# Re-laid Q/K scratch with fewer stacking DMAs, plus re-timed first-norm, table-load, x1-save and residual-load steps

A Trainium2 kernel in raw Bass, reviewed for correctness before it was run.

## The reference

~~~python
import numpy as np
import jax
import jax.numpy as jnp
def _softmax(x, axis=-1):
    return jax.nn.softmax(x, axis=axis)
def _gelu(x):
    return jax.nn.gelu(x, approximate=True)
def _silu(x):
    return jax.nn.silu(x)
def _sigmoid(x):
    return jax.nn.sigmoid(x)
def _layernorm(x, axis=-1, eps=1e-05):
    m = jnp.mean(x, axis=axis, keepdims=True)
    v = jnp.var(x, axis=axis, keepdims=True)
    return (x - m) / jnp.sqrt(v + eps)
def _scatter_add(tgt, idx, src, axis=0):
    return tgt.at[idx].add(src)
def _segment_sum(src, seg, n):
    return jax.ops.segment_sum(src, seg, n)
kernel_name = 'mk_cond_seq_d2_seqx_r4_797be2'
def setup_inputs(seed: int=0):
    np.random.seed(seed)
    _w = jnp.asarray
    def _rec_inputs():
        import jax
        import jax.numpy as jnp
        _rk = jax.random.key(seed)
        x = -0.000125 + 0.9999 * jax.random.normal(jax.random.fold_in(_rk, 1), (8, 256, 256), jnp.float32)
        _lenS = 256 - jax.random.randint(jax.random.fold_in(_rk, 7), (8,), 0, max(1, 256 // 4) + 1, jnp.int32)
        _lenS2 = 256 - jax.random.randint(jax.random.fold_in(_rk, 8), (8,), 0, max(1, 256 // 4) + 1, jnp.int32)
        cond_256 = 0.0061147 + 1.02565 * jax.random.normal(jax.random.fold_in(_rk, 11), (8, 64), jnp.float32)
        fside_BxS_0 = -0.00265932 + 1.00408 * jax.random.normal(jax.random.fold_in(_rk, 12), (8, 256), jnp.float32)
        return (x, cond_256, fside_BxS_0)
    x, cond_256, fside_BxS_0 = _rec_inputs()
    def _L0_cond_setup():
        import jax, jax.numpy as jnp
        import numpy as np
        DIM = 256
        BN = 128
        H = 64
        DELTA_SCALE = 0.1
        key = jax.random.key(seed)
        ks = jax.random.split(key, 10)
        B, L = (16, 512)
        def init(k, shape, fan_in):
            bound = 1.0 / np.sqrt(fan_in)
            return jax.random.uniform(k, shape, jnp.float32, -bound, bound)
        return {'x': jax.random.normal(ks[0], (B, L, DIM), jnp.float32), 'h_lang': jax.random.normal(ks[1], (B, H), jnp.float32), 'Wd': init(ks[2], (BN, DIM), DIM), 'bd': init(ks[3], (BN,), DIM), 'Wu': init(ks[4], (DIM, BN), BN), 'bu': init(ks[5], (DIM,), BN), 'Wdd': init(ks[6], (BN * DIM, H), H), 'bdd': init(ks[7], (BN * DIM,), H), 'Wdu': init(ks[8], (DIM * BN, H), H), 'bdu': init(ks[9], (DIM * BN,), H)}
    _L0_cond_all = _L0_cond_setup()
    _L0_cond_in = {k: v for k, v in _L0_cond_all.items() if k in ('Wd', 'bd', 'Wu', 'bu', 'Wdd', 'bdd', 'Wdu', 'bdu')}
    del _L0_cond_all
    def _L1_cond_setup():
        import jax, jax.numpy as jnp
        import numpy as np
        import math
        H = 256
        NH = 16
        DH = H // NH
        EPS = 1e-05
        def _layernorm(x):
            m = jnp.mean(x, axis=-1, keepdims=True)
            v = jnp.mean((x - m) ** 2, axis=-1, keepdims=True)
            return (x - m) / jnp.sqrt(v + EPS)
        def _gelu_tanh(x):
            c = math.sqrt(2.0 / math.pi)
            return 0.5 * x * (1.0 + jnp.tanh(c * (x + 0.044715 * x ** 3)))
        key = jax.random.key(seed)
        ks = jax.random.split(key, 12)
        B, P = (16, 256)
        s = 0.02
        inp = {'x': jax.random.normal(ks[0], (B, P, H), jnp.float32), 't_embd': jax.random.normal(ks[1], (B, 64), jnp.float32), 'c_embd': jax.random.normal(ks[2], (B, H), jnp.float32), 'W_t1': jax.random.normal(ks[3], (H, 64), jnp.float32) * s, 'b_t1': jnp.zeros((H,), jnp.float32), 'W_t2': jax.random.normal(ks[4], (H, H), jnp.float32) * s, 'b_t2': jnp.zeros((H,), jnp.float32), 'W_c': jax.random.normal(ks[5], (6 * H, H), jnp.float32) * s, 'b_c': jnp.zeros((6 * H,), jnp.float32), 'W_qkv': jax.random.normal(ks[6], (3 * H, H), jnp.float32) * s, 'b_qkv': jnp.zeros((3 * H,), jnp.float32), 'W_o': jax.random.normal(ks[7], (H, H), jnp.float32) * s, 'b_o': jnp.zeros((H,), jnp.float32), 'W_f1': jax.random.normal(ks[8], (4 * H, H), jnp.float32) * s, 'b_f1': jnp.zeros((4 * H,), jnp.float32), 'W_f2': jax.random.normal(ks[9], (H, 4 * H), jnp.float32) * s, 'b_f2': jnp.zeros((H,), jnp.float32)}
        return inp
    _L1_cond_all = _L1_cond_setup()
    _L1_cond_in = {k: v for k, v in _L1_cond_all.items() if k in ('W_t1', 'b_t1', 'W_t2', 'b_t2', 'W_c', 'b_c', 'W_qkv', 'b_qkv', 'W_o', 'b_o', 'W_f1', 'b_f1', 'W_f2', 'b_f2')}
    del _L1_cond_all
    return {'x': x, 'cond_256': cond_256, 'fside_BxS_0': fside_BxS_0, 'L0_cond_Wd': _L0_cond_in['Wd'], 'L0_cond_bd': _L0_cond_in['bd'], 'L0_cond_Wu': _L0_cond_in['Wu'], 'L0_cond_bu': _L0_cond_in['bu'], 'L0_cond_Wdd': _L0_cond_in['Wdd'], 'L0_cond_bdd': _L0_cond_in['bdd'], 'L0_cond_Wdu': _L0_cond_in['Wdu'], 'L0_cond_bdu': _L0_cond_in['bdu'], 'L1_cond_W_t1': _L1_cond_in['W_t1'], 'L1_cond_b_t1': _L1_cond_in['b_t1'], 'L1_cond_W_t2': _L1_cond_in['W_t2'], 'L1_cond_b_t2': _L1_cond_in['b_t2'], 'L1_cond_W_c': _L1_cond_in['W_c'], 'L1_cond_b_c': _L1_cond_in['b_c'], 'L1_cond_W_qkv': _L1_cond_in['W_qkv'], 'L1_cond_b_qkv': _L1_cond_in['b_qkv'], 'L1_cond_W_o': _L1_cond_in['W_o'], 'L1_cond_b_o': _L1_cond_in['b_o'], 'L1_cond_W_f1': _L1_cond_in['W_f1'], 'L1_cond_b_f1': _L1_cond_in['b_f1'], 'L1_cond_W_f2': _L1_cond_in['W_f2'], 'L1_cond_b_f2': _L1_cond_in['b_f2']}
def reference(x, cond_256, fside_BxS_0, L0_cond_Wd, L0_cond_bd, L0_cond_Wu, L0_cond_bu, L0_cond_Wdd, L0_cond_bdd, L0_cond_Wdu, L0_cond_bdu, L1_cond_W_t1, L1_cond_b_t1, L1_cond_W_t2, L1_cond_b_t2, L1_cond_W_c, L1_cond_b_c, L1_cond_W_qkv, L1_cond_b_qkv, L1_cond_W_o, L1_cond_b_o, L1_cond_W_f1, L1_cond_b_f1, L1_cond_W_f2, L1_cond_b_f2):
    import jax
    import jax.numpy as jnp
    def _L0_cond_ref(x, h_lang, Wd, bd, Wu, bu, Wdd, bdd, Wdu, bdu):
        import jax, jax.numpy as jnp
        import numpy as np
        DIM = 256
        BN = 128
        H = 64
        DELTA_SCALE = 0.1
        B, L, D = x.shape
        dWd = ((h_lang @ Wdd.T + bdd) * DELTA_SCALE).reshape(B, BN, D)
        dWu = ((h_lang @ Wdu.T + bdu) * DELTA_SCALE).reshape(B, D, BN)
        Wd_b = Wd + dWd
        Wu_b = Wu + dWu
        down = jax.nn.relu(jnp.einsum('bld,bnd->bln', x, Wd_b) + bd)
        up = jnp.einsum('bln,bdn->bld', down, Wu_b) + bu
        return x + up
    def _L1_cond_ref(x, t_embd, c_embd, W_t1, b_t1, W_t2, b_t2, W_c, b_c, W_qkv, b_qkv, W_o, b_o, W_f1, b_f1, W_f2, b_f2):
        import jax, jax.numpy as jnp
        import numpy as np
        import math
        H = 256
        NH = 16
        DH = H // NH
        EPS = 1e-05
        def _layernorm(x):
            m = jnp.mean(x, axis=-1, keepdims=True)
            v = jnp.mean((x - m) ** 2, axis=-1, keepdims=True)
            return (x - m) / jnp.sqrt(v + EPS)
        def _gelu_tanh(x):
            c = math.sqrt(2.0 / math.pi)
            return 0.5 * x * (1.0 + jnp.tanh(c * (x + 0.044715 * x ** 3)))
        B, P, _ = x.shape
        t = jax.nn.silu(t_embd @ W_t1.T + b_t1) @ W_t2.T + b_t2
        cond = jax.nn.silu(t + c_embd) @ W_c.T + b_c
        g1, b1, g2, b2, a1, a2 = jnp.split(cond, 6, axis=-1)
        res1 = x
        h = _layernorm(x) * g1[:, None, :] + b1[:, None, :]
        qkv = h @ W_qkv.T + b_qkv
        q, k, v = jnp.split(qkv, 3, axis=-1)
        q = q.reshape(B, P, NH, DH).transpose(0, 2, 1, 3)
        k = k.reshape(B, P, NH, DH).transpose(0, 2, 1, 3)
        v = v.reshape(B, P, NH, DH).transpose(0, 2, 1, 3)
        scores = jnp.einsum('bhqd,bhkd->bhqk', q, k) / math.sqrt(DH)
        attn = jax.nn.softmax(scores, axis=-1)
        o = jnp.einsum('bhqk,bhkd->bhqd', attn, v)
        o = o.transpose(0, 2, 1, 3).reshape(B, P, H)
        o = o @ W_o.T + b_o
        x = res1 + o * a1[:, None, :]
        res2 = x
        h = _layernorm(x) * g2[:, None, :] + b2[:, None, :]
        h = _gelu_tanh(h @ W_f1.T + b_f1) @ W_f2.T + b_f2
        x = res2 + h * a2[:, None, :]
        return x
    x = _L0_cond_ref(x, cond_256, L0_cond_Wd, L0_cond_bd, L0_cond_Wu, L0_cond_bu, L0_cond_Wdd, L0_cond_bdd, L0_cond_Wdu, L0_cond_bdu)
    x = _L1_cond_ref(x, cond_256, fside_BxS_0, L1_cond_W_t1, L1_cond_b_t1, L1_cond_W_t2, L1_cond_b_t2, L1_cond_W_c, L1_cond_b_c, L1_cond_W_qkv, L1_cond_b_qkv, L1_cond_W_o, L1_cond_b_o, L1_cond_W_f1, L1_cond_b_f1, L1_cond_W_f2, L1_cond_b_f2)
    return x
_drawn_inputs = setup_inputs
def setup_inputs(seed=0):
    import zlib
    import numpy as np
    out = dict(_drawn_inputs(seed))
    spreads = {'L1_cond_b_t1': (0.0, 0.8),
     'L1_cond_b_t2': (0.0, 0.8),
     'L1_cond_b_c': (0.0, 0.635),
     'L1_cond_b_qkv': (0.0, 0.8),
     'L1_cond_b_o': (0.0, 0.457),
     'L1_cond_b_f1': (0.0, 0.8),
     'L1_cond_b_f2': (0.0, 0.436)}
    factors = {'L0_cond_bd': 3.124,
     'L1_cond_W_t1': 8.0,
     'L1_cond_W_t2': 8.0,
     'L1_cond_W_qkv': 8.0,
     'L1_cond_W_o': 7.736,
     'L1_cond_W_f1': 8.0,
     'L1_cond_W_f2': 7.088}
    for name, (base, spread) in spreads.items():
        noise = np.random.default_rng([zlib.crc32(name.encode()), seed]).standard_normal(out[name].shape)
        drawn = base * np.exp(spread * noise) if base else spread * noise
        out[name] = jnp.asarray(drawn.astype(out[name].dtype))
    for name, factor in factors.items():
        out[name] = (out[name] * factor).astype(out[name].dtype)
    return out
~~~

## The kernel before

This version passed the check below.

Parts that the change does not touch are left out, as marked.

~~~python
import concourse.bass as bass
from concourse import mybir
from contextlib import ExitStack
FP32 = mybir.dt.float32
F32R = mybir.dt.float32r
ALU = mybir.AluOpType
ACT = mybir.ActivationFunctionType
AX = mybir.AxisListType
B = 8
P = 256
D = 256
BN = 128
HC = 64
NH, DH = 16, 16
F = 1024
KT = D // 128
TT = P // 128
FT = F // 128
EPS = 1e-5
DELTA_SCALE = 0.1
G, HALF, PP = 2, 2, 4
SET = G * HALF
STK = 3 * DH
MROW = 2 * STK
STACK_DMAS = 3 * HALF
HI_PARTS = ((0, 1, 2), (0, 2, 1))
KH = 2
NCHUNK = 16
CHUNK = 2048
RING = 3
C_BD, C_BT1, C_BT2, C_EMB = 0, 1, 3, 5
C_BC = C_EMB + KT * B
C_BQKV = C_BC + 8 * B
C_BF1 = C_BQKV + 6 * B
C_END = C_BF1 + FT * B
T_G1, T_QB, T_KB, T_VB, T_G2, T_F1 = 0, 2, 4, 6, 8, 10
NPAR = 18
NPAR_A = 6
SM_STEPS = NH // 2 * TT
ST_STEPS = NH
SET_STEPS = ST_STEPS // SET
S_BANKS = 3
B_Q, B_K, B_V = 1, 2, 0
M0, M1 = 3, 4
VAL = 5
X, Y = 6, 7
F1_BANKS = (Y, X, Y, X)
def build(nc, x_tok, x_feat, cols_in, hbd_in, ident_in, base_in, small_w, wc_in, wqkv_in, wf1_in, wdelta_in,
          wf2_in, wo_in, rows_in, bcrow_in, out):
    ctx = ExitStack()
    with ctx:
        def sb(name, shape, dt=FP32):
            return ctx.enter_context(nc.sbuf_tensor(name, shape, dt))
        def sem(name):
            return ctx.enter_context(nc.semaphore(name))
# ... lines 56 to 58 left out
        wf2 = [sb(f"wf2_{p}", [128, FT, D], F32R) for p in ("hi", "lo")]
        k_stack = [sb(f"k_stack{i}", [128, PP, G, P], F32R) for i in range(2)]
        q_stack = [sb(f"q_stack{i}", [128, HALF, PP, G, P], F32R) for i in range(2)]
        ring = sb("ring", [128, RING, CHUNK])
        probs = [ring[:, i, :].rearrange("p (j t q) -> p j t q", j=PP, t=TT) for i in range(2)]
        gelu_f = ring[:, 0, :].rearrange("p (f n) -> p f n", f=FT)
        a2y, h2T_f = [ring[:, 2, i * 512:(i + 1) * 512].rearrange("p (k n) -> p k n", k=KT) for i in (2, 3)]
        x2 = [ring[:, 2, i * 512:(i + 1) * 512].rearrange("p (t n) -> p t n", t=TT) for i in range(2)]
        g_hi = sb("g_hi", [128, FT, P], F32R)
        g_lo = sb("g_lo", [128, FT, P], F32R)
        qk_parts = g_hi[:, :, :].rearrange("p (w h g) n -> p w h g n", w=2, h=2)
        arena = sb("arena", [128, 6656])
        wc = arena[:, 0:3072].rearrange("p (k n) -> p k n", k=KT)
# ... lines 72 to 75 left out
        wf1_f = ring[:, NCHUNK % RING, :].rearrange("p (k n) -> p k n", k=KT)
        def tile(at):
            return arena[:, at:at + 512].rearrange("p (t n) -> p t n", t=2)
        x_in = [tile(0), tile(512)]
        h1T_f = tile(1024)
# ... lines 81 to 115 left out
        bn2 = sb("bn2", [128, TT, 6])
        mv1 = sb("mv1", [128, TT, 2])
        mv2 = sb("mv2", [128, TT, 2])
        ve1 = sb("ve1", [128, TT])
        ve2 = sb("ve2", [128, TT])
        rs1 = sb("rs1", [128, TT])
        rs2 = sb("rs2", [128, TT])
        a_sb = sb("a_sb", [B, 2 * D])
        scrap = sb("scrap", [128, 2])
        PS = ctx.enter_context(nc.psum_tensor("PS", [128, 8, 512], FP32))
        def bank(n):
            return PS[:, n, :]
        qk_scr = nc.dram_tensor("qk_scr", (2, 128, 3, G * P), FP32).ap()
        a_scr = nc.dram_tensor("a_scr", (B, 2 * D), FP32).ap()
        x1_scr = nc.dram_tensor("x1_scr", (B, P, D), FP32).ap()
        (ld_const, ld_small, ld_wc, ld_wqkv, ld_wf1, ld_x, ld_xT, ld_a12, stored, a_saved) = map(sem, (
            "ld_const", "ld_small", "ld_wc", "ld_wqkv", "ld_wf1", "ld_x", "ld_xT", "ld_a12", "stored", "a_saved"))
        (ld_rows, ld_x2, x1_saved, h1T_f_ready, h2T_f_ready) = map(sem, (
            "ld_rows", "ld_x2", "x1_saved", "h1T_f_ready", "h2T_f_ready"))
        ld_ring = [sem(f"ld_ring{i}") for i in range(RING)]
        (delta_done, delta_copied, deltaT_done, delta_ready) = map(sem, (
            "delta_done", "delta_copied", "deltaT_done", "delta_ready"))
        (pe_cond, act_cond, dve_cond, w_hi, w_lo, init_done, pool_init, ones_set) = map(sem, (
            "pe_cond", "act_cond", "dve_cond", "w_hi", "w_lo", "init_done", "pool_init",
            "ones_set"))
        (xb_ready, wd_ready, pa_ready, pt_ready, down_done, relu_ready, up_done, x1_ready, st1_ready, rs1_ready,
         h1_ready, h1tr_done, h1T_hi, h1T_lo, q_done, q_hi, q_lo, k_done, k_hi, k_lo, v_done, v_ready) = map(sem, (
            "xb_ready", "wd_ready", "pa_ready", "pt_ready", "down_done", "relu_ready", "up_done", "x1_ready",
            "st1_ready", "rs1_ready", "h1_ready", "h1tr_done", "h1T_hi", "h1T_lo", "q_done", "q_hi", "q_lo",
            "k_done", "k_hi", "k_lo", "v_done", "v_ready"))
        (q_saved, k_saved, q_stacked, k_stacked, sm_done, sm_read, mtr_done, negmaxT_ready, m_stacked, st_done,
         exp_done, pv_done, o_copied, otr_done, rden_ready, o_ready, ontr_done, oT_hi, oT_lo, wo_done) = map(sem, (
            "q_saved", "k_saved", "q_stacked", "k_stacked", "sm_done", "sm_read", "mtr_done", "negmaxT_ready",
            "m_stacked", "st_done", "exp_done", "pv_done", "o_copied", "otr_done", "rden_ready", "o_ready",
            "ontr_done", "oT_hi", "oT_lo", "wo_done"))
        (abias_ready, x2base_ready, a1o_ready, x2_ready, st2_ready, rs2_ready, h2_ready, x2b_ready, h2tr_done, h2T_hi,
         h2T_lo, f1_done, gelu_done, g_hi_done, g_lo_done, f2_done, a2y_ready, x3_ready, ve1_ready, ve2_ready,
         bns1_ready, bns2_ready) = map(sem, (
            "abias_ready", "x2base_ready", "a1o_ready", "x2_ready", "st2_ready", "rs2_ready", "h2_ready", "x2b_ready",
            "h2tr_done", "h2T_hi", "h2T_lo", "f1_done", "gelu_done", "g_hi_done", "g_lo_done", "f2_done",
            "a2y_ready", "x3_ready", "ve1_ready", "ve2_ready",
# ... lines 157 to 159 left out
        def real(b):
            return not isinstance(b, int) or 0 <= b < B
        def later(b, n=1):
            return not isinstance(b, int) or b >= n
        def one(b):
            return b.unsqueeze(1).to_broadcast([128, TT, D])
        block = ctx.enter_context(nc.Block())
        @block.sync
        def _(sp):
# ... lines 169 to 174 left out
            def load_front(b, par_):
                if later(b):
                    sp.wait_ge(down_done, nth(b, 1, 0))
                sp.dma_start(xT, x_feat[bass.ds(b, 1)].rearrange("o (k p) n -> p (o k) n", p=128)).then_inc(ld_xT, 16)
                if later(b, 2):
                    sp.wait_ge(x1_saved, nth(b - 1, 16, 0))
                    sp.wait_ge(h1_ready, nth(b - 1, 1, 0))
                sp.dma_start(x_in[par_], x_tok[bass.ds(b, 1)].rearrange("o (t p) n -> p (o t) n", p=128))\
                  .then_inc(ld_x, 16)
            def save_x1(b, par_):
                sp.wait_ge(x1_ready, nth(b, 1, 1))
                sp.dma_start(x1_scr[bass.ds(b, 1)].rearrange("o (t p) n -> p (o t) n", p=128), x_in[par_])\
                  .then_inc(x1_saved, 16)
            def store(b, par_):
                sp.wait_ge(x3_ready, nth(b, 1, 1))
                sp.dma_start(out[bass.ds(b, 1)].rearrange("o (t p) n -> p (o t) n", p=128), x2[par_])\
                  .then_inc(stored, 16)
            def load_residual(b, par_):
                if later(b, 2):
                    sp.wait_ge(stored, nth(b - 1, 16, 0))
                if not real(b + 2):
                    sp.wait_ge(x1_saved, nth(b, 16, 16))
                sp.dma_start(x2[par_], x1_scr[bass.ds(b, 1)].rearrange("o (t p) n -> p (o t) n", p=128))\
                  .then_inc(ld_x2, 16)
                sp.dma_start(a12[par_].rearrange("p t n -> p (t n)"),
                             a_scr[bass.ds(b, 1), :].to_broadcast([128, 2 * D])).then_inc(ld_a12, 16)
            def save_qk(b, w, hi, lo, saved, stacked):
                if later(b):
                    sp.wait_ge(stacked, nth(b, STACK_DMAS * 16, 0))
                first, second, last = HI_PARTS[w]
                sp.wait_ge(hi, nth(b, 1, 1))
                sp.dma_start(qk_scr[w, :, first:second + 1:second - first],
                             qk_parts[:, w, 0].rearrange("p g n -> p (g n)").unsqueeze(1)
                             .to_broadcast([128, 2, G * P]).bitcast(FP32)).then_inc(saved, 16)
                sp.wait_ge(lo, nth(b, 1, 1))
                sp.dma_start(qk_scr[w, :, last], qk_parts[:, w, 1].rearrange("p g n -> p (g n)").bitcast(FP32))\
                  .then_inc(saved, 16)
            def stack(b, w, dst, saved, done):
                sp.wait_ge(saved, nth(b, 32, 32))
                for half in range(HALF):
                    at = half * STK
                    to = dst[at:at + STK, half] if w == 0 else dst[at:at + STK]
                    for part in range(3):
                        sp.dma_start(to[part * DH:(part + 1) * DH].rearrange("d j g n -> d j (g n)").bitcast(FP32),
                                     qk_scr[w, half * 64:half * 64 + 64, part].rearrange("(j d) n -> d j n", d=DH))\
                          .then_inc(done, 16)
            def phase1(i, par_):
                if real(i + 2):
                    load_front(i + 2, par_)
                if real(i + 1):
                    save_qk(i + 1, 0, q_hi, q_lo, q_saved, q_stacked)
                if real(i):
                    sp.wait_ge(negmaxT_ready, nth(i, 1, 1))
                    sp.dma_start(q_stack[par_][MROW:MROW + 1].rearrange("o a j g n -> o (a j g) n").bitcast(FP32),
                                 negmaxT[:, :].bitcast(FP32)).then_inc(m_stacked, 16)
                if real(i + 1):
                    save_qk(i + 1, 1, k_hi, k_lo, k_saved, k_stacked)
                    stack(i + 1, 0, q_stack[1 - par_], q_saved, q_stacked)
                    stack(i + 1, 1, k_stack[1 - par_], k_saved, k_stacked)
            def phase2(i, par_):
                if real(i - 2):
# ... lines 236 to 238 left out
                if real(i + 2):
                    save_x1(i + 2, par_)
            sp.dma_start(cols[:, :], cols_in).then_inc(ld_const, 16)
            sp.dma_start(hbd[:, :, :], hbd_in).then_inc(ld_const, 16)
# ... lines 243 to 254 left out
            for n in range(8, NCHUNK):
                load_chunk(n)
                if n == 9:
                    sp.wait_ge(pe_cond, 4)
                    load_front(0, 0)
                if n == 13:
                    load_front(1, 1)
            for n in range(NCHUNK, NCHUNK + 3):
                load_chunk(n)
            sp.wait_ge(dve_cond, 3)
            sp.dma_start(a_scr, a_sb[:, :]).then_inc(a_saved, 16)
            save_x1(0, 0)
            save_x1(1, 1)
            save_qk(0, 0, q_hi, q_lo, q_saved, q_stacked)
            save_qk(0, 1, k_hi, k_lo, k_saved, k_stacked)
            sp.wait_ge(pool_init, 5)
            stack(0, 0, q_stack[0], q_saved, q_stacked)
            stack(0, 1, k_stack[0], k_saved, k_stacked)
            load_front(2, 0)
            save_qk(1, 0, q_hi, q_lo, q_saved, q_stacked)
            save_qk(1, 1, k_hi, k_lo, k_saved, k_stacked)
            stack(1, 0, q_stack[1], q_saved, q_stacked)
            stack(1, 1, k_stack[1], k_saved, k_stacked)
            sp.wait_ge(negmaxT_ready, 1)
            sp.dma_start(q_stack[0][MROW:MROW + 1].rearrange("o a j g n -> o (a j g) n").bitcast(FP32),
                         negmaxT[:, :].bitcast(FP32)).then_inc(m_stacked, 16)
            sp.wait_ge(a_saved, 16)
            sp.wait_ge(w_lo, 4)
            phase2(0, 0)
            phase1(1, 1)
            phase2(1, 1)
            with sp.Fori(2, B - 3, 2) as j:
# ... lines 287 to 294 left out
        def _(pool):
# ... lines 296 to 305 left out
            def residual(b, par_):
                if later(b):
                    pool.wait_ge(x2b_ready, nth(b, 1, 0))
                pool.wait_ge(ld_a12, nth(b, 16, 16))
# ... lines 310 to 312 left out
                pool.wait_ge(abias_ready, nth(b, 2, 1))
                pool.tensor_tensor(x2[par_], x2[par_], one(a1bo), ALU.add).then_inc(x2base_ready, 1)
            def residual_end(b, par_):
                rstd(b, st2_ready, mv2, ve2, ve2_ready, rs2, rs2_ready)
# ... lines 317 to 366 left out
        def _(act):
            def relu(b, at):
                act.wait_ge(down_done, nth(b, 1, 1))
                if isinstance(b, int) and b == 1:
                    act.wait_ge(up_done, 1)
                act.activation(downT, PS[:, at, 0:P], ACT.Relu, bias=cols[:, C_BD:C_BD + 1]).then_inc(relu_ready, 1)
            def tiles(out, at, func, column=None, scale=False):
                for f in range(KT):
                    kw = {} if column is None else {"scale" if scale else "bias": column(f)}
                    last = act.activation(out[:, f, :], PS[:, at, f * P:(f + 1) * P], func, **kw)
                return last
            def h1T_high(b, at):
                act.wait_ge(h1tr_done, nth(b, 1, 1))
                act.wait_ge(pa_ready, nth(b, 1, 1))
                for out_, done in ((h1T[0], h1T_hi), (h1T_f, h1T_f_ready)):
                    tiles(out_, at, ACT.Copy, lambda f: par_a[:, T_G1 + f:T_G1 + f + 1], scale=True).then_inc(done, 1)
            def h2T_high(b, par_):
                act.wait_ge(h2tr_done, nth(b, 1, 1))
                for out_, done in ((h2T[0], h2T_hi), (h2T_f, h2T_f_ready)):
                    tiles(out_, Y, ACT.Copy, lambda f: par_t[par_][:, T_G2 - NPAR_A + f:T_G2 - NPAR_A + f + 1],
                          scale=True).then_inc(done, 1)
            def q_high(b):
                act.wait_ge(q_done, nth(b, 1, 1))
                if later(b):
                    act.wait_ge(q_saved, nth(b, 32, 0))
                tiles(qk_parts[:, 0, 0], B_Q, ACT.Identity, lambda f: par_a[:, T_QB + f:T_QB + f + 1]).then_inc(q_hi, 1)
            def k_high(b):
                act.wait_ge(k_done, nth(b, 1, 1))
                if later(b):
                    act.wait_ge(k_saved, nth(b, 32, 0))
                tiles(qk_parts[:, 1, 0], B_K, ACT.Identity, lambda f: par_a[:, T_KB + f:T_KB + f + 1]).then_inc(k_hi, 1)
            def copy_v(b, par_):
                act.wait_ge(v_done, nth(b, 1, 1))
                for t in range(TT):
                    last = act.activation(v_aug[par_][:, t, :, 0:DH],
                                          PS[:, B_V, t * D:(t + 1) * D].rearrange("p (h n) -> p h n", n=DH), ACT.Copy)
                last.then_inc(v_ready, 1)
            def copy_negmax(i):
                act.wait_ge(mtr_done, nth(i, 1, 1))
                if later(i):
                    act.wait_ge(m_stacked, nth(i, 16, 0))
                act.activation(negmaxT[:, :], PS[0:NH, X, 0:P], ACT.Copy).then_inc(negmaxT_ready, 1)
            def copy_o(i, pair_):
                act.wait_ge(pv_done, nth(i, SET, 2 * pair_ + 2))
                act.activation(o_aug[:, 2 * pair_:2 * pair_ + 2, :].rearrange("p s n -> p (s n)"), bank(VAL), ACT.Copy)\
                   .then_inc(o_copied, 1)
            def table(func):
                act.activation(scrap[:, 1:2], scrap[:, 0:1], func)
            def phase1(i, par_):
                b, a, c = i + 1, i - 1, i - 2
                if real(b):
                    q_high(b)
                if real(a):
                    copy_o(a, 1)
                if real(i):
                    copy_negmax(i)
                if real(b):
                    k_high(b)
                    copy_v(b, 1 - par_)
                if real(c):
                    table(ACT.Gelu_apprx_tanh)
                if real(a):
                    act.wait_ge(ontr_done, nth(a, 1, 1))
                    act.wait_ge(pt_ready, nth(a, 1, 1))
                    tiles(oT[0], M0, ACT.Identity, lambda f: par_t[1 - par_][:, f:f + 1]).then_inc(oT_hi, 1)
                if real(c):
                    for m in range(4):
                        act.wait_ge(f1_done, nth(c, 4, m + 1))
                        for f in range(2):
                            col = T_F1 - NPAR_A + 2 * m + f
                            last = act.activation(gelu_f[:, 2 * m + f, :], PS[:, F1_BANKS[m], f * P:(f + 1) * P],
                                                  ACT.Gelu_apprx_tanh, bias=par_t[par_][:, col:col + 1])
                        last.then_inc(gelu_done, 1)
                    if real(i):
                        table(ACT.Exp)
            def phase2(i, par_):
                a, c = i - 1, i - 2
# ... lines 444 to 449 left out
                for n in range(ST_STEPS):
                    s, j = n // SET_STEPS, n % SET_STEPS
                    act.wait_ge(st_done, nth(i, ST_STEPS, n + 1))
                    if s >= 2 and j == 0:
                        act.wait_ge(pv_done, nth(i, SET, s - 1))
                    act.activation(probs[s % 2][:, j].rearrange("p t q -> p (t q)"), bank(n % S_BANKS), ACT.Exp,
                                   scale=DH ** -0.5).then_inc(exp_done, 1)
                    if n == 0 and real(i + 2):
                        relu(i + 2, X)
                    if n == 3 and real(a):
                        h2T_high(a, 1 - par_)
                    if n == 11:
                        copy_o(i, 0)
                    if n == 12 and real(i + 2):
                        h1T_high(i + 2, X)
            def copy_delta(n):
                act.wait_ge(delta_done, 2 * n + 2)
                if n >= 2:
                    act.wait_ge(deltaT_done, n - 1)
                act.activation(dtmp[:, n % 2, :], bank(n % 2), ACT.Copy).then_inc(delta_copied, 1)
            def weights_high(n, w):
                act.wait_ge(ld_ring[n % RING], 16 * (n // RING + 1))
                size = w[0].shape[1] * w[0].shape[2]
                act.activation(w[0][:, :, :].rearrange("p k n -> p (k n)"), ring[:, n % RING, 0:size], ACT.Copy)\
                   .then_inc(w_hi, 1)
            act.wait_ge(ld_const, 16 * 4)
            act.wait_ge(pe_cond, 1)
            for f in range(KT):
                last = act.activation(s1[:, f, :], PS[:, M1, f * B:(f + 1) * B], ACT.Silu,
                                      bias=cols[:, C_BT1 + f:C_BT1 + f + 1])
            last.then_inc(act_cond, 1)
            act.wait_ge(dve_cond, 1)
            act.activation(s2[:, :, :], z2[:, :, :], ACT.Silu).then_inc(act_cond, 1)
# ... lines 483 to 516 left out
        def _(dve):
            def cut(lo, x, hi):
                return dve.tensor_tensor(lo, x, hi.bitcast(FP32), ALU.subtract)
            def stats(b, x, ready, bn, bn_ready, mv, st_ready):
                dve.wait_ge(ready, nth(b, 1, 1))
                for t in range(TT):
                    last = dve.bn_stats(bn[:, t, :], x[:, t, :])
                last.then_inc(bn_ready, 1)
                dve.wait_ge(init_done, 1)
                dve.wait_ge(bn_ready, nth(b, 1, 1))
                for t in range(TT):
                    last = dve.bn_aggr(mv[:, t, :], bn[:, t, :])
                last.then_inc(st_ready, 1)
            def normalise(b, h, x, mv, rs, rs_ready, h_ready):
                dve.wait_ge(rs_ready, nth(b, 1, 1))
                for t in range(TT):
                    last = dve.tensor_scalar(h[:, t, :], x[:, t, :], mv[:, t, 0:1], rs[:, t:t + 1],
                                             ALU.subtract, ALU.mult)
                last.then_inc(h_ready, 1)
            def low_part(b, hi_ready, lo_ready, lo, hi, at, column, op):
                dve.wait_ge(hi_ready, nth(b, 1, 1))
                for f in range(KT):
                    last = dve.scalar_tensor_tensor(lo[:, f, :], PS[:, at, f * P:(f + 1) * P], column(f),
                                                    hi[:, f, :].bitcast(FP32), op, ALU.subtract)
                last.then_inc(lo_ready, 1)
            def adapter_down(b):
                if later(b):
                    dve.wait_ge(down_done, nth(b, 1, 0))
                dve.tensor_copy(wd_cur, w_ad[:, bass.ds(b, 1), 0:D].rearrange("p o (k n) -> p (o k) n", k=KT))\
                   .then_inc(wd_ready, 1)
            def parameters_a(b):
                if later(b):
                    dve.wait_ge(k_hi, nth(b, 1, 0))
                    dve.wait_ge(k_lo, nth(b, 1, 0))
                dve.tensor_copy(par_a[:, :], par[:, bass.ds(b, 1), 0:NPAR_A].rearrange("p o n -> p (o n)"))\
                   .then_inc(pa_ready, 1)
            def x1_stats(b, par_, at):
                dve.wait_ge(up_done, nth(b, 1, 1))
                dve.wait_ge(xb_ready, nth(b, 1, 1))
                dve.tensor_tensor(x_in[par_], bank(at).rearrange("p (t n) -> p t n", t=TT), x_in[par_], ALU.add)\
                   .then_inc(x1_ready, 1)
                stats(b, x_in[par_], x1_ready, bn1, bns1_ready, mv1, st1_ready)
            def norm1(b, par_):
                if later(b):
                    dve.wait_ge(h1tr_done, nth(b, 1, 0))
                normalise(b, h1, x_in[par_], mv1, rs1, rs1_ready, h1_ready)
            def q_low(b):
                low_part(b, q_hi, q_lo, qk_parts[:, 0, 1], qk_parts[:, 0, 0], B_Q,
                         lambda f: par_a[:, T_QB + f:T_QB + f + 1], ALU.add)
            def k_low(b):
                low_part(b, k_hi, k_lo, qk_parts[:, 1, 1], qk_parts[:, 1, 0], B_K,
                         lambda f: par_a[:, T_KB + f:T_KB + f + 1], ALU.add)
            def o_divided(a, par_):
                dve.wait_ge(otr_done, nth(a, 1, 1))
                o4 = PS[:, M0:M0 + 2, :].rearrange("p t (h n) -> p t h n", n=32)
                dve.reciprocal(rden[:, :, :], o4[:, :, :, DH]).then_inc(rden_ready, 1)
                dve.wait_ge(rden_ready, nth(a, 1, 1))
                for t in range(TT):
                    last = dve.tensor_tensor(o_tok[:, t, :].rearrange("p (h n) -> p h n", n=DH), o4[:, t, :, 0:DH],
                                             rden[:, t, :].unsqueeze(2).to_broadcast([128, NH, DH]), ALU.mult)
                last.then_inc(o_ready, 1)
            def residual(a, par_):
                dve.wait_ge(wo_done, nth(a, 1, 1))
                dve.wait_ge(x2base_ready, nth(a, 1, 1))
                dve.tensor_tensor(h2, bank(M1).rearrange("p (t n) -> p t n", t=TT), one(a12[par_][:, 0, :]), ALU.mult)\
                   .then_inc(a1o_ready, 1)
# ... lines 583 to 590 left out
            def mlp_end(c, par_):
                dve.wait_ge(f2_done, nth(c, 1, 1))
                if later(c):
                    dve.wait_ge(x3_ready, nth(c, 1, 0))
                dve.tensor_tensor(a2y, bank(VAL).rearrange("p (t n) -> p t n", t=TT), one(a12[par_][:, 1, :]), ALU.mult)\
                   .then_inc(a2y_ready, 1)
            def phase1(i, par_):
# ... lines 598 to 600 left out
                if real(a):
                    if later(a, 2):
                        dve.wait_ge(gelu_done, nth(a - 1, 4, 0))
                    dve.tensor_copy(par_t[1 - par_][:, :], par[:, bass.ds(a, 1), NPAR_A:NPAR].rearrange("p o n -> p (o n)"))\
                       .then_inc(pt_ready, 1)
                if real(a):
                    o_divided(a, 1 - par_)
                if real(b):
                    k_low(b)
                if real(a):
                    low_part(a, oT_hi, oT_lo, oT[1], oT[0], M0, lambda f: par_t[1 - par_][:, f:f + 1], ALU.add)
                if real(c):
                    if real(b):
                        dve.wait_ge(q_saved, nth(b, 32, 32))
                    gelu_cut(c, 0)
                if real(a):
                    residual(a, 1 - par_)
                if real(c):
                    gelu_cut(c, 1)
                if real(a):
                    stats(a, x2[1 - par_], x2_ready, bn2, bns2_ready, mv2, st2_ready)
                if real(c):
                    if real(b):
                        dve.wait_ge(k_saved, nth(b, 32, 32))
                    gelu_cut(c, 2)
                if real(a):
                    normalise(a, h2, x2[1 - par_], mv2, rs2, rs2_ready, h2_ready)
                if real(c):
                    gelu_cut(c, 3)
                if real(i + 2):
                    adapter_down(i + 2)
                    parameters_a(i + 2)
            def row_max(b, n):
                s, t, j = n // 4, n // 2 % 2, 2 * (n % 2)
                g, half = s // HALF, s % HALF
                at = half * PP * G + j * G + g
                dve.wait_ge(sm_done, nth(b, SM_STEPS, n + 1))
                dve.tensor_reduce(negmax[:, t, at:at + G + 1:G], bank(M0 + n % 2).rearrange("p (j n) -> p j n", j=2),
                                  AX.X, ALU.max, negate=True).then_inc(sm_read, 1)
            def phase2(i, par_):
                a, c = i - 1, i - 2
                if real(c):
                    mlp_end(c, par_)
                for n in range(SM_STEPS):
                    if real(i + 1):
                        row_max(i + 1, n)
                    if n == 4 and real(i + 2):
                        x1_stats(i + 2, par_, X)
                    if n == 6 and real(i + 2):
                        norm1(i + 2, par_)
            for i in range(2):
                dve.memset(k_stack[i][MROW:MROW + 1].bitcast(FP32), 1.0).then_inc(ones_set, 1)
            dve.wait_ge(ld_const, 16 * 4)
            dve.wait_ge(pe_cond, 2)
            for f in range(KT):
                last = dve.scalar_tensor_tensor(z2[:, f, :], PS[:, VAL, f * B:(f + 1) * B], cols[:, C_BT2 + f:C_BT2 + f + 1],
                                                cols[:, C_EMB + f * B:C_EMB + (f + 1) * B], ALU.add, ALU.add)
            last.then_inc(dve_cond, 1)
            def add_delta(n):
                w = n // 4
                if n == 0:
                    dve.scalar_tensor_tensor(base[:, 0:512], base[:, 512:1024], DELTA_SCALE, base[:, 0:512],
# ... lines 663 to 666 left out
                dve.scalar_tensor_tensor(w_ad[:, :, c0:c0 + 64].rearrange("p b c -> p c b"),
                                         bank(2 + n % 2).rearrange("p (c b) -> p c b", b=B), DELTA_SCALE,
                                         base[:, c0:c0 + 64].unsqueeze(2).to_broadcast([128, 64, B]),
                                         ALU.mult, ALU.add).then_inc(delta_ready, 1)
            def weights_low(n, w):
# ... lines 672 to 693 left out
            parameters_a(0)
            add_delta(2)
            for i in range(2):
                last = dve.memset(v_aug[i][:, :, :, DH:32], 1.0)
            last.then_inc(init_done, 1)
            add_delta(3)
            dve.wait_ge(delta_ready, 4)
            adapter_down(0)
            for n in range(4, NCHUNK // 2):
                add_delta(n)
                if n == 6:
                    adapter_down(1)
            x1_stats(0, 0, X)
            norm1(0, 0)
            x1_stats(1, 1, Y)
            norm1(1, 1)
            q_low(0)
            k_low(0)
            parameters_a(1)
            weights_low(NCHUNK, wf1)
            q_low(1)
            k_low(1)
            dve.wait_ge(pe_cond, 6)
            dve.tensor_tensor(par[:, :, T_F1:T_F1 + FT].rearrange("p b c -> p c b"),
                              PS[:, VAL, 0:FT * B].rearrange("p (c b) -> p c b", b=B),
                              cols[:, C_BF1:C_BF1 + FT * B].rearrange("p (c b) -> p c b", b=B), ALU.add).then_inc(dve_cond, 1)
            weights_low(NCHUNK + 1, wf2)
# ... lines 721 to 737 left out
        def _(pe):
            def three(out, terms, first=True, last=True, **kw):
                n = len(terms)
                for i, (lhs, rhs) in enumerate(terms):
                    for a, c in ((0, 0), (0, 1), (1, 0)):
                        m = pe.matmul(out, lhs[a], rhs[c], start=first and i == 0 and a == c == 0,
                                      stop=last and i == n - 1 and a == 1, **kw)
                return m
            def pair(x, *at):
                return [p[at] for p in x]
            full = slice(None)
            def down(b, at):
                pe.wait_ge(ld_xT, nth(b, 16, 16))
                pe.wait_ge(wd_ready, nth(b, 1, 1))
                for k in range(KT):
                    m = pe.matmul(PS[:, at, 0:P], wd_cur[:, k, :], xT[:, k, :], start=k == 0, stop=k == KT - 1)
                m.then_inc(down_done, 1)
            def up(b, at):
                pe.wait_ge(relu_ready, nth(b, 1, 1))
                for t in range(TT):
                    m = pe.matmul(PS[:, at, t * D:(t + 1) * D], downT[:, t * 128:(t + 1) * 128],
                                  w_ad[:, bass.ds(b, 1), D:2 * D].rearrange("p o n -> p (o n)"), start=True, stop=True)
                m.then_inc(up_done, 1)
            def transpose4(out, x):
# ... lines 762 to 765 left out
                return m
            def h1_transpose(b, at):
                pe.wait_ge(h1_ready, nth(b, 1, 1))
                transpose4(bank(at), h1).then_inc(h1tr_done, 1)
            def h2_transpose(a):
                pe.wait_ge(h2_ready, nth(a, 1, 1))
                transpose4(bank(Y), h2).then_inc(h2tr_done, 1)
            def project_tile(w, at, g):
                c = slice((w * G + g) * 128, (w * G + g + 1) * 128)
                return three(PS[:, at, g * P:(g + 1) * P],
                             [(pair(wqkv, full, k, c), pair(h1T, full, k, full)) for k in range(KT)])
            def project_q():
# ... lines 778 to 824 left out
            def mlp_out(c):
                for k in range(FT):
                    if k % 2 == 0:
                        pe.wait_ge(g_lo_done, nth(c, 4, k // 2 + 1))
                    for t in range(TT):
                        col = slice(t * 128, (t + 1) * 128)
                        m = three(PS[:, VAL, t * D:(t + 1) * D],
                                  [(pair((g_hi, g_lo), full, k, col), pair(wf2, full, k, full))],
                                  first=k == 0 and t == 0, last=k == FT - 1, skip_group_check=True)
                m.then_inc(f2_done, 1)
            def max_step(b, par_, n):
                s, t, j = n // 4, n // 2 % 2, 2 * (n % 2)
                g, half = s // HALF, s % HALF
                if n == 0:
                    pe.wait_ge(q_stacked, nth(b, STACK_DMAS * 16, STACK_DMAS * 16))
                    pe.wait_ge(k_stacked, nth(b, STACK_DMAS * 16, STACK_DMAS * 16))
                if n == 1 and later(b, 2):
                    pe.wait_ge(a1o_ready, nth(b - 2, 1, 1))
                if n >= 2:
                    pe.wait_ge(sm_read, nth(b, SM_STEPS, n - 1))
                for p in range(2):
                    m = pe.matmul(PS[:, M0 + n % 2, p * P:(p + 1) * P],
                                  q_stack[par_][0:MROW, half, j + p, g, t * 128:(t + 1) * 128],
                                  k_stack[par_][0:MROW, j + p, g, :], start=True, stop=True)
                m.then_inc(sm_done, 1)
            def score_step(b, par_, n):
                s, j = n // SET_STEPS, n % SET_STEPS
                g, half = s // HALF, s % HALF
                if n >= S_BANKS:
                    pe.wait_ge(exp_done, nth(b, ST_STEPS, n - S_BANKS + 1))
# ... lines 855 to 942 left out
            def delta_transpose(n):
# ... lines 944 to 949 left out
                m.then_inc(deltaT_done, 1)
            def columns(at, tiles, w, x):
                for c in range(tiles):
                    for k in range(KT):
# ... lines 954 to 1027 left out
def kernel(x, cond_256, fside_BxS_0, L0_cond_Wd, L0_cond_bd, L0_cond_Wu, L0_cond_bu, L0_cond_Wdd, L0_cond_bdd,
# ... lines 1029 to 1071 left out
    args = {k: nc.dram_tensor(k, v.shape, mybir.dt.from_np(v.dtype), kind="ExternalInput").ap()
            for k, v in arrays.items()}
    args["out"] = nc.dram_tensor("out", (B, P, D), FP32, kind="ExternalOutput").ap()
# ... lines 1075 to 1078 left out
~~~

## The change

The Q and K high/low parts go to a DRAM scratch laid out by head group, part and head dimension, so that one DMA per half rebuilds a 48-row stack instead of three. The broadcast save of the high part becomes two plain DMAs, and the semaphore counts follow. The first layernorm of the item two ahead is spread over later row-max steps, its scaled transpose is read earlier on ScalarE, and the Gelu table load and the second x1 save are moved off busy spots. The residual load also waits until the previous item's residual base has been formed.

~~~diff
--- before.py
+++ after.py
@@ -21,10 +21,10 @@
 G, HALF, PP = 2, 2, 4
 SET = G * HALF
 STK = 3 * DH
 MROW = 2 * STK
-STACK_DMAS = 3 * HALF
-HI_PARTS = ((0, 1, 2), (0, 2, 1))
+STACK_DMAS = HALF
+STACK_PARTS = ((0, 1, 2), (0, 2, 1))
 KH = 2
 NCHUNK = 16
 CHUNK = 2048
 RING = 3
@@ -124,9 +124,9 @@
         scrap = sb("scrap", [128, 2])
         PS = ctx.enter_context(nc.psum_tensor("PS", [128, 8, 512], FP32))
         def bank(n):
             return PS[:, n, :]
-        qk_scr = nc.dram_tensor("qk_scr", (2, 128, 3, G * P), FP32).ap()
+        qk_scr = nc.dram_tensor("qk_scr", (2, HALF * PP, 3, DH, G * P), FP32).ap()
         a_scr = nc.dram_tensor("a_scr", (B, 2 * D), FP32).ap()
         x1_scr = nc.dram_tensor("x1_scr", (B, P, D), FP32).ap()
         (ld_const, ld_small, ld_wc, ld_wqkv, ld_wf1, ld_x, ld_xT, ld_a12, stored, a_saved) = map(sem, (
             "ld_const", "ld_small", "ld_wc", "ld_wqkv", "ld_wf1", "ld_x", "ld_xT", "ld_a12", "stored", "a_saved"))
@@ -191,8 +191,10 @@
                   .then_inc(stored, 16)
             def load_residual(b, par_):
                 if later(b, 2):
                     sp.wait_ge(stored, nth(b - 1, 16, 0))
+                if later(b):
+                    sp.wait_ge(x2base_ready, nth(b, 1, 0))
                 if not real(b + 2):
                     sp.wait_ge(x1_saved, nth(b, 16, 16))
                 sp.dma_start(x2[par_], x1_scr[bass.ds(b, 1)].rearrange("o (t p) n -> p (o t) n", p=128))\
                   .then_inc(ld_x2, 16)
@@ -200,25 +202,24 @@
                              a_scr[bass.ds(b, 1), :].to_broadcast([128, 2 * D])).then_inc(ld_a12, 16)
             def save_qk(b, w, hi, lo, saved, stacked):
                 if later(b):
                     sp.wait_ge(stacked, nth(b, STACK_DMAS * 16, 0))
-                first, second, last = HI_PARTS[w]
+                first, second, last = STACK_PARTS[w]
                 sp.wait_ge(hi, nth(b, 1, 1))
-                sp.dma_start(qk_scr[w, :, first:second + 1:second - first],
-                             qk_parts[:, w, 0].rearrange("p g n -> p (g n)").unsqueeze(1)
-                             .to_broadcast([128, 2, G * P]).bitcast(FP32)).then_inc(saved, 16)
+                for part in (first, second):
+                    sp.dma_start(qk_scr[w, :, part], qk_parts[:, w, 0].rearrange("p g n -> p (g n)").bitcast(FP32))\
+                      .then_inc(saved, 16)
                 sp.wait_ge(lo, nth(b, 1, 1))
                 sp.dma_start(qk_scr[w, :, last], qk_parts[:, w, 1].rearrange("p g n -> p (g n)").bitcast(FP32))\
                   .then_inc(saved, 16)
             def stack(b, w, dst, saved, done):
-                sp.wait_ge(saved, nth(b, 32, 32))
+                sp.wait_ge(saved, nth(b, 48, 48))
                 for half in range(HALF):
                     at = half * STK
                     to = dst[at:at + STK, half] if w == 0 else dst[at:at + STK]
-                    for part in range(3):
-                        sp.dma_start(to[part * DH:(part + 1) * DH].rearrange("d j g n -> d j (g n)").bitcast(FP32),
-                                     qk_scr[w, half * 64:half * 64 + 64, part].rearrange("(j d) n -> d j n", d=DH))\
-                          .then_inc(done, 16)
+                    sp.dma_start(to.rearrange("r j g n -> r j (g n)").bitcast(FP32),
+                                 qk_scr[w, half * PP:(half + 1) * PP].rearrange("j part d n -> (part d) j n"))\
+                      .then_inc(done, 16)
             def phase1(i, par_):
                 if real(i + 2):
                     load_front(i + 2, par_)
                 if real(i + 1):
@@ -263,15 +264,15 @@
                 load_chunk(n)
             sp.wait_ge(dve_cond, 3)
             sp.dma_start(a_scr, a_sb[:, :]).then_inc(a_saved, 16)
             save_x1(0, 0)
-            save_x1(1, 1)
             save_qk(0, 0, q_hi, q_lo, q_saved, q_stacked)
             save_qk(0, 1, k_hi, k_lo, k_saved, k_stacked)
             sp.wait_ge(pool_init, 5)
             stack(0, 0, q_stack[0], q_saved, q_stacked)
             stack(0, 1, k_stack[0], k_saved, k_stacked)
             load_front(2, 0)
+            save_x1(1, 1)
             save_qk(1, 0, q_hi, q_lo, q_saved, q_stacked)
             save_qk(1, 1, k_hi, k_lo, k_saved, k_stacked)
             stack(1, 0, q_stack[1], q_saved, q_stacked)
             stack(1, 1, k_stack[1], k_saved, k_stacked)
@@ -387,14 +388,14 @@
                           scale=True).then_inc(done, 1)
             def q_high(b):
                 act.wait_ge(q_done, nth(b, 1, 1))
                 if later(b):
-                    act.wait_ge(q_saved, nth(b, 32, 0))
+                    act.wait_ge(q_saved, nth(b, 48, 0))
                 tiles(qk_parts[:, 0, 0], B_Q, ACT.Identity, lambda f: par_a[:, T_QB + f:T_QB + f + 1]).then_inc(q_hi, 1)
             def k_high(b):
                 act.wait_ge(k_done, nth(b, 1, 1))
                 if later(b):
-                    act.wait_ge(k_saved, nth(b, 32, 0))
+                    act.wait_ge(k_saved, nth(b, 48, 0))
                 tiles(qk_parts[:, 1, 0], B_K, ACT.Identity, lambda f: par_a[:, T_KB + f:T_KB + f + 1]).then_inc(k_hi, 1)
             def copy_v(b, par_):
                 act.wait_ge(v_done, nth(b, 1, 1))
                 for t in range(TT):
@@ -419,13 +420,13 @@
                 if real(a):
                     copy_o(a, 1)
                 if real(i):
                     copy_negmax(i)
+                if real(c):
+                    table(ACT.Gelu_apprx_tanh)
                 if real(b):
                     k_high(b)
                     copy_v(b, 1 - par_)
-                if real(c):
-                    table(ACT.Gelu_apprx_tanh)
                 if real(a):
                     act.wait_ge(ontr_done, nth(a, 1, 1))
                     act.wait_ge(pt_ready, nth(a, 1, 1))
                     tiles(oT[0], M0, ACT.Identity, lambda f: par_t[1 - par_][:, f:f + 1]).then_inc(oT_hi, 1)
@@ -459,9 +460,9 @@
                     if n == 3 and real(a):
                         h2T_high(a, 1 - par_)
                     if n == 11:
                         copy_o(i, 0)
-                    if n == 12 and real(i + 2):
+                    if n == 10 and real(i + 2):
                         h1T_high(i + 2, X)
             def copy_delta(n):
                 act.wait_ge(delta_done, 2 * n + 2)
                 if n >= 2:
@@ -549,13 +550,14 @@
                     dve.wait_ge(k_hi, nth(b, 1, 0))
                     dve.wait_ge(k_lo, nth(b, 1, 0))
                 dve.tensor_copy(par_a[:, :], par[:, bass.ds(b, 1), 0:NPAR_A].rearrange("p o n -> p (o n)"))\
                    .then_inc(pa_ready, 1)
-            def x1_stats(b, par_, at):
+            def x1_sum(b, par_, at):
                 dve.wait_ge(up_done, nth(b, 1, 1))
                 dve.wait_ge(xb_ready, nth(b, 1, 1))
                 dve.tensor_tensor(x_in[par_], bank(at).rearrange("p (t n) -> p t n", t=TT), x_in[par_], ALU.add)\
                    .then_inc(x1_ready, 1)
+            def stats1(b, par_):
                 stats(b, x_in[par_], x1_ready, bn1, bns1_ready, mv1, st1_ready)
             def norm1(b, par_):
                 if later(b):
                     dve.wait_ge(h1tr_done, nth(b, 1, 0))
@@ -610,9 +612,9 @@
                 if real(a):
                     low_part(a, oT_hi, oT_lo, oT[1], oT[0], M0, lambda f: par_t[1 - par_][:, f:f + 1], ALU.add)
                 if real(c):
                     if real(b):
-                        dve.wait_ge(q_saved, nth(b, 32, 32))
+                        dve.wait_ge(q_saved, nth(b, 48, 48))
                     gelu_cut(c, 0)
                 if real(a):
                     residual(a, 1 - par_)
                 if real(c):
@@ -620,9 +622,9 @@
                 if real(a):
                     stats(a, x2[1 - par_], x2_ready, bn2, bns2_ready, mv2, st2_ready)
                 if real(c):
                     if real(b):
-                        dve.wait_ge(k_saved, nth(b, 32, 32))
+                        dve.wait_ge(k_saved, nth(b, 48, 48))
                     gelu_cut(c, 2)
                 if real(a):
                     normalise(a, h2, x2[1 - par_], mv2, rs2, rs2_ready, h2_ready)
                 if real(c):
@@ -643,12 +645,15 @@
                     mlp_end(c, par_)
                 for n in range(SM_STEPS):
                     if real(i + 1):
                         row_max(i + 1, n)
-                    if n == 4 and real(i + 2):
-                        x1_stats(i + 2, par_, X)
-                    if n == 6 and real(i + 2):
-                        norm1(i + 2, par_)
+                    if real(i + 2):
+                        if n == 4:
+                            x1_sum(i + 2, par_, X)
+                        if n == 5:
+                            stats1(i + 2, par_)
+                        if n == 7:
+                            norm1(i + 2, par_)
             for i in range(2):
                 dve.memset(k_stack[i][MROW:MROW + 1].bitcast(FP32), 1.0).then_inc(ones_set, 1)
             dve.wait_ge(ld_const, 16 * 4)
             dve.wait_ge(pe_cond, 2)
@@ -702,11 +707,13 @@
             for n in range(4, NCHUNK // 2):
                 add_delta(n)
                 if n == 6:
                     adapter_down(1)
-            x1_stats(0, 0, X)
+            x1_sum(0, 0, X)
+            stats1(0, 0)
             norm1(0, 0)
-            x1_stats(1, 1, Y)
+            x1_sum(1, 1, Y)
+            stats1(1, 1)
             norm1(1, 1)
             q_low(0)
             k_low(0)
             parameters_a(1)
~~~

## The check

The check is the build for the chip, then a run in the instruction-level simulator with its race detector on. The run must end, and the outputs must be finite and agree with the reference within bounds. The ways it can end:

A. it passes
B. a data race: two accesses to the same memory (SBUF, PSUM or DRAM) that nothing orders, a PSUM bank conflict among them
C. a semaphore race: a wait that different increments can meet, or an increment or clear that is not ordered with a wait and can change what the wait sees
D. deadlock or hang: instructions wait on each other for ever, whether the build finds the cycle, the simulator stops, or the run times out
E. NaN or inf turns up in an output or on the way
F. wrong values: finite, but they differ from the reference by more than the check allows
G. a read of memory that was never written or still holds another tile's data, or an access out of bounds
H. the build refuses the kernel: no space, an operand or instruction that the hardware rules do not allow, or a check of the builder such as low-precision accumulation
I. the chip stops the program with an error

## The review, before the run

**Scratch layout.**
- `qk_scr[w, :, part]` is (8, 16, 512) and receives a (128, 512) source in row order. Partition p = half·64 + j·16 + d therefore lands at [half·4 + j, part, d].
- `stack` reads `"j part d n -> (part d) j n"`. The part stride is 16·512 and the d stride is 512, so the two merge into 48 rows.
- Row part·16 + d, column j receives what the three old DMAs put there. `STACK_PARTS` keeps the old order: Q is hi, hi, lo and K is hi, lo, hi. Every element read has been written.

**DMA shapes.** A (8, 16, 512) destination against a (128, 512) source is new. The passing version already sends `negmaxT[:, :]` (16, 256) into a (1, 16, 256) view on one partition, so strict shape equality is not demanded. A check that only drops unit dimensions would still refuse the new pair. This is a real but small build risk.

**Counts.**
- `saved` rises by 3·16 = 48 per item. `stack` waits for 48(b+1), `q_high` and `k_high` for 48b, and the two DVE waits before `gelu_cut(c, 0)` and `gelu_cut(c, 2)` for 48(b+1).
- `stacked` rises by 2·16 = 32. Its waits use `STACK_DMAS * 16` = 32 in `save_qk` and `max_step`.
- The Trainium skill's DMA page says only the full count means that the data has landed. Every wait here is for a full count.

**Reuse.**
- `qk_scr` is rewritten only after `stacked` reaches 32b.
- `qk_parts` high is rewritten after 48b. The low part follows `q_hi` or `k_hi`, so it is covered too.
- `q_stack[1 - par_]` is overwritten after SP has waited for `negmaxT_ready` of item i. ScalarE produces that after all exps of item i−1, so the old score matmuls have finished.
- The stack destinations, rows 0–47 and 48–95, are disjoint from each other and from row 96.

**`load_residual` wait.** `x2base_ready >= b` needs Pool's `residual(b-1)`, whose loads SP issued one item earlier.
- For b ≥ 2 the wait is already implied. `store(b-2)` needs `mlp_end(b-2)`, and DVE reaches that only after its own `x2base_ready` wait for b−1.
- For b = 1 it needs `residual(0)`, fed by `load_residual(0)`. Nothing in the shown code makes that depend on SP's later work.

**`save_x1(1, 1)` moved.** `load_front(2, 0)` needs only `x1_saved >= 16`, which save 0 alone supplies and which is now unambiguous. `load_front(3)` still waits for 32 with save 2 issued, as before. `load_residual(1)` follows that wait, so `x1_scr[1]` is written before it is read.

**DVE re-timing.** `x1_sum`, `stats1` and `norm1` run after row-max steps 4, 5 and 7. `stats` still waits on `x1_ready`, and `norm1` still waits on `rs1_ready` and on the old transpose. `bn1`, `mv1` and `h1` are reused in the same order. PE's `h1_transpose` must now follow `max_step` 7 instead of 6.

**ScalarE re-timing, the place of least trust.** `h1T_high` now waits for `h1tr_done` after exp 10, ahead of `copy_o(i, 0)` at n = 11.
- At that point 11 exps of the item are done. `score_step(n)` needs n−2, so PE can run through step 13.
- If `h1_transpose` stood behind step 14, or behind a third PV set that waits for `o_copied`, PE and ScalarE would wait on each other for ever.
- The PE loop is left out. Each `max_step(n)` waits for row max n−2, so `h1_ready` arrives before `max_step` 10. A transpose around steps 8 to 10 is the natural place and satisfies both bounds.
- Reading bank X earlier only strengthens the order against its next writer.

**Table load.** `table(ACT.Gelu_apprx_tanh)` now precedes Identity and Copy calls. The skill's ScalarE page says such cheap functions are in every table set, so no value changes. `scrap` is touched only by ScalarE in the shown code.

**Numerics.** Arithmetic and dtypes are unchanged. The bitcasts to FP32 remain.

Chances: A 74, B 4, C 4, D 8, E 1, F 2, G 1, H 5, I 1.

Forecast: A

## The result

The version passed the check.

## An earlier try

An earlier version of this change failed with a semaphore race:

~~~text
SemaphoreRace: SP (I-128) waits for semaphore $112 x1_saved >= 16, which can be met by SP (I-105) (incremented it to 16) and also by SP (I-107) (incremented it to 32): on hardware the wait may pass after either.
~~~

From that version to this one:

~~~diff
--- before.py
+++ after.py
@@ -186,18 +186,20 @@
                 sp.dma_start(x1_scr[bass.ds(b, 1)].rearrange("o (t p) n -> p (o t) n", p=128), x_in[par_])\
                   .then_inc(x1_saved, 16)
             def store(b, par_):
                 sp.wait_ge(x3_ready, nth(b, 1, 1))
                 sp.dma_start(out[bass.ds(b, 1)].rearrange("o (t p) n -> p (o t) n", p=128), x2[par_])\
                   .then_inc(stored, 16)
             def load_residual(b, par_):
                 if later(b, 2):
                     sp.wait_ge(stored, nth(b - 1, 16, 0))
+                if later(b):
+                    sp.wait_ge(x2base_ready, nth(b, 1, 0))
                 if not real(b + 2):
                     sp.wait_ge(x1_saved, nth(b, 16, 16))
                 sp.dma_start(x2[par_], x1_scr[bass.ds(b, 1)].rearrange("o (t p) n -> p (o t) n", p=128))\
                   .then_inc(ld_x2, 16)
                 sp.dma_start(a12[par_].rearrange("p t n -> p (t n)"),
                              a_scr[bass.ds(b, 1), :].to_broadcast([128, 2 * D])).then_inc(ld_a12, 16)
             def save_qk(b, w, hi, lo, saved, stacked):
                 if later(b):
                     sp.wait_ge(stacked, nth(b, STACK_DMAS * 16, 0))
@@ -257,25 +259,25 @@
                     sp.wait_ge(pe_cond, 4)
                     load_front(0, 0)
                 if n == 13:
                     load_front(1, 1)
             for n in range(NCHUNK, NCHUNK + 3):
                 load_chunk(n)
             sp.wait_ge(dve_cond, 3)
             sp.dma_start(a_scr, a_sb[:, :]).then_inc(a_saved, 16)
             save_x1(0, 0)
-            save_x1(1, 1)
             save_qk(0, 0, q_hi, q_lo, q_saved, q_stacked)
             save_qk(0, 1, k_hi, k_lo, k_saved, k_stacked)
             sp.wait_ge(pool_init, 5)
             stack(0, 0, q_stack[0], q_saved, q_stacked)
             stack(0, 1, k_stack[0], k_saved, k_stacked)
             load_front(2, 0)
+            save_x1(1, 1)
             save_qk(1, 0, q_hi, q_lo, q_saved, q_stacked)
             save_qk(1, 1, k_hi, k_lo, k_saved, k_stacked)
             stack(1, 0, q_stack[1], q_saved, q_stacked)
             stack(1, 1, k_stack[1], k_saved, k_stacked)
             sp.wait_ge(negmaxT_ready, 1)
             sp.dma_start(q_stack[0][MROW:MROW + 1].rearrange("o a j g n -> o (a j g) n").bitcast(FP32),
                          negmaxT[:, :].bitcast(FP32)).then_inc(m_stacked, 16)
             sp.wait_ge(a_saved, 16)
             sp.wait_ge(w_lo, 4)
~~~

## Which parts matter

Each of these was run through the same check:

- the change without its part at lines 267 to 391 (from `save_x1(1, 1)`) of the kernel before: failed with a semaphore race ("SemaphoreRace: SP (I-128) waits for semaphore $112 x1_saved >= 16, which can be met by SP (I-105) (incremented it to 16) and also by SP (I-107) (incremented it to 32): on hardware the wait may pass after either.")

## Why

**The save order, which the runs decide.** `load_front(2, 0)` waits for `x1_saved` at `nth(b - 1, 16, 0)`, which is 16. It must mean that item 0's x1 has left `x_in[0]`, because the load then overwrites that tile. In this version only `save_x1(0, 0)` has been issued by then, so only that save can supply the 16.

The earlier try issued `save_x1(1, 1)` first and failed: the wait "can be met by SP (I-105) (incremented it to 16) and also by SP (I-107) (incremented it to 32)". Leaving the move out of the final version gives the same message. By line count that part also takes in the `q_high` wait at 391, but the reported race is on `x1_saved`. The new `x2base_ready` wait stays in that run, so it does not cure this race.

**Why the old order passed before.** No run states this; the following is inferred. The Trainium skill's DMA page says that the number of SDMA engines is the largest divisor, up to 16, common to both patterns' slowest dims. It also says that a semaphore write lands after every earlier write of its own SDMA engine.
- The old `qk_scr[w, :, last]` had 128 rows, hence 16 engines. Waiting for `saved` in `stack` then covered both x1 saves.
- The new `qk_scr[w, :, part]` is (8, 16, 512), hence 8 engines. The same wait says nothing about the other 8, so the x1 saves lose their cover.

**The later trips.** At `load_front(i + 2)`, save i+1 is already issued while the wait asks for saves up to i. One chain in the printed code keeps them apart:
- `stack(i, …)` is issued after save i and has 48 rows on both sides, hence 16 engines.
- `max_step(i, …, 0)` waits for `q_stacked` and `k_stacked`.
- `row_max(i, 4)` precedes `x1_sum(i + 1, …)`, which gives the `x1_ready` that `save_x1(i + 1, …)` awaits.

For i = 1 the chain starts from `save_x1(1, 1)`, which stands before `stack(1, …)`. A source carried with the 3 parts outermost would cut the engines to 3 and break this chain (not run). For i ≥ 2 a second chain stands beside it: `load_front(i + 1, …)` is issued after save i, and its 128-row `ld_xT` load comes before `x1_sum(i + 1, …)` through `down`, `relu` and `up`. For i = 1 `load_front(2, 0)` now stands before `save_x1(1, 1)`, so that second chain is missing.

**Counts.** `save_qk` now adds 48 per item, and all five waits say 48: one in `stack`, two on ScalarE, two on DVE. A DVE wait left at 32 would let `gelu_cut` write `g_hi` while a save still reads `qk_parts` there (not run). `stacked` adds 32 per item, and every wait uses `STACK_DMAS * 16`.

**Layout.** Partition half·64 + j·16 + d lands at [half·4 + j, part, d], and `"j part d n -> (part d) j n"` reads it back as row part·16 + d. `STACK_PARTS` keeps hi, hi, lo for Q and hi, lo, hi for K. The build took the (8, 16, 512) against (128, 512) pair.

**ScalarE order.** `h1T_high` moved to n = 10, ahead of `copy_o(i, 0)`. At that point 11 exps are done, so PE can reach score step 13. The PE loop is left out, but the run ended, so the transpose does not stand behind something that ScalarE still owes.

**Not settled.** No run leaves out the `x2base_ready` wait alone; the earlier try lacked it together with the move. The review argues that it is implied for b ≥ 2, with the code that raises `x3_ready` left out; for b = 1 it orders the first residual loads before the second are issued. Whether the check needs it is not run.

## On a chip

The pass leaves open whether a chip splits these DMAs over 16 engines as the chain from save i to save i+1 needs; if none of item 1's stack DMAs used all 16, this chain would not cover save 1 for the `x1_saved` wait of `load_front(3, 1)`. This rests on the engine-count rule cited above and on the code; no chip run is shown.

## The review in hindsight

The forecast was right, and the review stated the deciding step: `load_front(2, 0)` needs only `x1_saved >= 16`, "which save 0 alone supplies and which is now unambiguous". The earlier try and the run with the move left out both confirm it.

One step was left open. "`load_front(3)` still waits for 32 with save 2 issued, as before" names the same pattern that failed in the earlier try and closes it with "as before". The DMAs between the saves had changed, so the old order was no longer an argument. The closing lines were available: the 48-row `stack`, the `q_stacked` and `k_stacked` waits in `max_step`, then `row_max` ahead of `x1_sum`.

The review put its least trust in the n = 10 move. That was reasonable with the PE loop left out, but the only fault shown in a run lay in the x1 saves.

## What to carry to other kernels

When two DMAs add to one semaphore, check that a wait for the first one's count cannot be met by the second in its place: issue the second after the wait, or show that the first has landed before the second is issued, or that both have landed before the wait. When the shape of a DMA issued from SP or ACT changes, redo this for older DMAs on the same queue, since such a completion covers earlier ones only on the SDMA engines it uses itself. A scratch layout with a small outer dim can take that cover away although no semaphore count near it looks wrong.
